# A change to a kernel

A Trainium2 kernel in raw Bass. Each change is traced through the code before it is run; then its result is given, and at the end why.

## The inputs

From the reference program:

~~~python
kernel_name = 'mk_prb_d1_jaxref_r8_953e90'
~~~

The reference program's inputs, by name, type and shape:

~~~text
L0_attn_x: float32 [8, 512, 128]
L0_attn_Wq: float32 [128, 128]
L0_attn_bq: float32 [128]
L0_attn_Wk: float32 [128, 128]
L0_attn_bk: float32 [128]
L0_attn_Wv: float32 [128, 128]
L0_attn_bv: float32 [128]
L0_attn_Wpos: float32 [128, 128]
L0_attn_Wf: float32 [128, 128]
L0_attn_bf: float32 [128]
L0_attn_u: float32 [16, 8]
L0_attn_v: float32 [16, 8]
L0_attn_gamma: float32 [128]
L0_attn_beta: float32 [128]
L0_ffn_W13: float32 [8, 128, 688]
L0_ffn_W2: float32 [8, 344, 128]
L0_ffn_Wr: float32 [128, 8]
~~~

## The kernel

This version passes the check below.

~~~python
from contextlib import ExitStack
import concourse.bass as bass
from concourse import mybir
ALU = mybir.AluOpType
ACT = mybir.ActivationFunctionType
AX = mybir.AxisListType
F32 = mybir.dt.float32
F16 = mybir.dt.float16
ds = bass.ds
P = 128
EPS = 1e-5
TOPK = 2
def build(nc, x, Wq, bq, Wk, bk, Wv, bv, Wpos, Wf, bf, u, v, gamma, beta, W13, W2, Wr, peT, ident, sel, tri, out):
    B, S, D = x.shape
    H, HD = u.shape
    E, F, _ = W2.shape
    T = S // P
    GH = 4
    NG = H // GH
    N = B * NG
    U = GH * T
    FT = -(-F // P)
    FW = [min(P, F - P * f) for f in range(FT)]
    NU = B * E // N
    SCALE = 1.0 / float(D) ** 0.5
    SLOT = P // GH
    assert D == P and S == T * P and SLOT == 4 * HD and NU == 2 and E == 8 and NG == 4
    HIDDEN_AT = {1: (0, 0), 3: (0, 1), 5: (0, 2), 7: (1, 0), 10: (1, 1), 12: (1, 2)}
    DOWN_AT = {0: (1, (0, 1)), 1: (1, (2, 3)), 8: (0, (0, 1)), 9: (0, (2, 3))}
    with ExitStack() as ctx:
        def sb(name, shape, dt=F32):
            return ctx.enter_context(nc.sbuf_tensor(name, shape, dt))
        def sem(name):
            return ctx.enter_context(nc.semaphore(name))
        scratch = nc.dram_tensor("scratch", [GH, S * (S + 1)], F32).ap()
        acc = sb("acc", [P, B, T, D])
        xnT = sb("xnT", [P, 2, B, S], F16)
        quT = sb("quT", [P, 2, B, S], F16)
        qvT = sb("qvT", [P, 2, B, S], F16)
        kT = sb("kT", [P, 2, B, S], F16)
        heads = sb("heads", [P, N, U * HD])
        vv = heads[:, :, :].bitcast(F16).rearrange("p n (c g k d) -> p n c g k d", c=T, g=GH, k=2)
        w13 = sb("w13", [P, 2, E, 2 * F], F16)
        w2 = sb("w2", [P, 2, E, FT, D], F16)
        pall = sb("pall", [P, NG, S], F16)
        idf = sb("idf", [P, P])
        selb = sb("selb", [P, 2, 2, NG, P], F16)
        cw = sb("cw", [P, B * T, E])
        wf_sb = sb("wf_sb", [P, D])
        sums = sb("sums", [P, 2, U])
        rs = sb("rs", [P, U])
        nmax = sb("nmax", [P, U])
        bdr = sb("bdr", [P, GH, T, S])
        bdw = sb("bdw", [P, 2, T, S + 1])
        qus = sb("qus", [P, S], F16)
        qvs = sb("qvs", [P, S], F16)
        ks = sb("ks", [P, S], F16)
        ps = sb("ps", [P, S], F16)
        PTh = sb("PTh", [P, 2, S], F16)
        PTl = sb("PTl", [P, 2, S], F16)
        tmp = sb("tmp", [P, U, HD])
        ob = sb("ob", [P, U * 2 * HD])
        hb = sb("hb", [P, 2, S])
        hh = sb("hh", [P, FT, S], F16)
        hl = sb("hl", [P, FT, S], F16)
        bank = [ctx.enter_context(nc.psum_tensor(f"bank{i}", [P, 512], F32)) for i in range(8)]
        ac_ps, y_ps, bd_ps, tp_ps, x1_ps, x3_ps, misc = bank[0], bank[1], bank[2], bank[3:5], bank[5], bank[6], bank[7]
        bdr_f = bdr[:, :, :, :].rearrange("p a t s -> p (a t s)")
        xn1 = bdr_f[:, 0:2 * S].rearrange("p (r t d) -> p r t d", r=2, t=T)
        xn2 = bdr_f[:, 2 * S:4 * S].rearrange("p (r t d) -> p r t d", r=2, t=T)
        x2T = bdr_f[:, 4 * S:6 * S].rearrange("p (r s) -> p r s", r=2)
        bdw_f = bdw[:, :, :, :].rearrange("p a t s -> p (a t s)")
        wstage = bdw_f[:, 0:2 * 2 * F].rearrange("p (r f) -> p r f", r=2)
        w2stage = bdw_f[:, 4 * F:4 * F + 2 * FT * D].rearrange("p (r f d) -> p r f d", r=2, f=FT)
        Sb_f = bdr_f[:, 6 * S:8 * S]
        wq_sb, wk_sb, wv_sb, wp_sb = (Sb_f[:, i * D:(i + 1) * D] for i in range(4))
        pe_sb = Sb_f[:, 4 * D:4 * D + S]
        Pb_f = bdr_f[:, 8 * S:10 * S]
        rows = Pb_f[0:7, 0:D]
        bv_bc = Pb_f[:, D:2 * D]
        bf_bc = Pb_f[:, 2 * D:3 * D]
        cols = Pb_f[:, 3 * D:3 * D + 8]
        wr_f = Pb_f[:, 3 * D + 8:3 * D + 8 + E]
        mv1 = Pb_f[:, 3 * D + 32:3 * D + 32 + 2 * T].rearrange("p (t k) -> p t k", k=2)
        mv2 = Pb_f[:, 3 * D + 48:3 * D + 48 + 2 * T].rearrange("p (t k) -> p t k", k=2)
        st6 = Pb_f[:, 3 * D + 64:3 * D + 64 + 6 * T].rearrange("p (t k) -> p t k", k=6)
        sd1 = Pb_f[:, 3 * D + 96:3 * D + 96 + T]
        sd2 = Pb_f[:, 3 * D + 104:3 * D + 104 + T]
        rd1 = Pb_f[:, 3 * D + 112:3 * D + 112 + T]
        rd2 = Pb_f[:, 3 * D + 120:3 * D + 120 + T]
        tri_sb = Pb_f[:, 4 * D:4 * D + E * E].rearrange("p (e j) -> p e j", j=E)
        BT = B * T
        lg = Pb_f[:, 5 * D:5 * D + BT * E].rearrange("p (i e) -> p i e", e=E)
        wr_h = qus[:, 0:E]
        wr_l = qus[:, E:2 * E]
        pT_h, pT_l = qvs[:, :], ks[:, :]
        mx = hb[:, 0, 0:BT]
        den = hb[:, 0, 64:64 + BT]
        rden = hb[:, 0, 128:128 + BT]
        rank = hb[:, 1, 0:BT * E].rearrange("p (i e) -> p i e", e=E)
        cmp1 = bdr_f[:, 0:BT * E * E].rearrange("p (i e j) -> p i e j", e=E, j=E)
        cmp2 = bdw_f[:, 0:BT * E * E].rearrange("p (i e j) -> p i e j", e=E, j=E)
        aT = bdr[:, 0, 0:2, :]
        def j_ring(su, f):
            return (FT * su + f) % 2
        def v_part(b, c, k):
            return vv[:, ds(b * NG, NG), c, :, k, :] if not isinstance(b, int) else vv[:, b * NG:(b + 1) * NG, c, :, k, :]
        def v_rows(c):
            return hb[:, 0, c * D:(c + 1) * D].rearrange("p (n g d) -> p n g d", n=NG, g=GH)
        RA = 3
        LT, LL, LV = 2, 3, 4
        names = """v_hi v_lo thi oc ou c_in w_in0 w_in1 x_in w13_hi w13_lo w2_hi w2_lo
            rowsT cols_c cols_s wr_hi wr_lo p_mm p_hi p_lo p_rep p_all mask
            st ag ve sd rd nrm1 st2 ag2 ve2 sd2 rd2 nrm2 accd x1T xhi xlo x2Tm x2Tc qkv qu_hi qv_hi k_hi qu_lo qv_lo k_lo v_c lgm lgc
            route ex selq cwd
            zc qrep krep vrep qus_r ks_r qvs_r ps_r
            ac bd bdev ttr ex_d t te pv rsd oev x13 thd a_d h_d hhi hlo y accs
            met gath fT fTc fy fo""".split()
        s = {n: sem(n) for n in names}
        s_bdw = [sem("bd_written0"), sem("bd_written1")]
        s_bdr = [sem(f"bd_read{g}") for g in range(GH)]
        s_out = sem("out_written")
        s_w = [s["w_in0"], s["w_in1"]]
        NCONST = 17
        block = ctx.enter_context(nc.Block())
        def ge(eng, name, value):
            if isinstance(value, int) and value < 1:
                return
            eng.wait_ge(s[name] if isinstance(name, str) else name, value)
        def met(eng):
            eng.sem_inc(s["met"], 1)
        def hi_lo_terms(n):
            return [(0, 0), (0, 1), (1, 0), (1, 1)][:n]
        @block.sync
        def _(sp):
            sp.dma_start(acc[:, :, :, :].rearrange("p b t d -> p b (t d)"),
                         x.rearrange("b (p t) d -> p b (t d)", t=T)).then_inc(s["x_in"], 16)
            for r, a in enumerate((bq, bk, u, v, gamma, beta)):
                a1 = a.rearrange("h d -> (h d)") if len(a.shape) == 2 else a
                sp.dma_start(rows[r:r + 1, :], a1.rearrange("(a d) -> a d", a=1)).then_inc(s["c_in"], 16)
            sp.dma_start(rows[6:7, :], bq.rearrange("(a d) -> a d", a=1)).then_inc(s["c_in"], 16)
            for dst, a in ((wq_sb, Wq), (wk_sb, Wk), (wv_sb, Wv), (wp_sb, Wpos), (wf_sb[:, :], Wf), (wr_f, Wr),
                           (pe_sb, peT), (idf[:, :], ident), (selb[:, :, :, :, :], sel)):
                sp.dma_start(dst, a).then_inc(s["c_in"], 16)
            sp.dma_start(bv_bc, bv.partition_broadcast(P)).then_inc(s["c_in"], 16)
            sp.dma_start(bf_bc, bf.partition_broadcast(P)).then_inc(s["c_in"], 16)
            sp.dma_start(tri_sb.rearrange("p e j -> p (e j)"), tri.partition_broadcast(P)).then_inc(s["mask"], 16)
            for e in range(E):
                r = e % 2
                ge(sp, "w2_lo", e - 1)
                sp.dma_start(wstage[:, r, :], W13[e]).then_inc(s_w[r], 16)
                sp.dma_start(w2stage[:, r, 0:FT - 1, :],
                             W2[e, 0:(FT - 1) * P, :].rearrange("(f p) d -> p f d", p=P)).then_inc(s_w[r], 16)
                sp.dma_start(w2stage[0:FW[-1], r, FT - 1, :], W2[e, (FT - 1) * P:F, :]).then_inc(s_w[r], 16)
            def write_scores(n, g):
                ge(sp, "bdev", U * n + T * (g + 1))
                met(sp)
                if not isinstance(n, int) or n > 0:
                    ge(sp, s_bdr[g], 16 * n)
                    met(sp)
                sp.dma_start(scratch[g].rearrange("(p w) -> p w", p=P),
                             bdw[:, g % 2, :, :].rearrange("p t s -> p (t s)")).then_inc(s_bdw[g % 2], 16)
            def read_scores(n, g):
                ge(sp, s_bdw[g % 2], 16 * (2 * n + g // 2 + 1))
                met(sp)
                ge(sp, "t", U * (n - 1) + T * (g + 1))
                met(sp)
                sp.dma_start(bdr[:, g, :, :].rearrange("p t s -> p (t s)"),
                             scratch[g, S:S * (S + 1)].rearrange("(p w) -> p w", p=P)).then_inc(s_bdr[g], 16)
            ge(sp, "w2_lo", E)
            for g in range(GH):
                write_scores(0, g)
            ge(sp, "cwd", 1)
            for g in range(RA):
                read_scores(0, g)
            def body(n, last):
                for g in range(GH):
                    if g + RA < GH:
                        read_scores(n, g + RA)
                    elif not last:
                        read_scores(n + 1, g + RA - GH)
                    if not last:
                        write_scores(n + 1, g)
            body(0, False)
            with sp.Fori(1, N - 1) as n:
                body(n, False)
            body(N - 1, True)
            with sp.Fori(0, B) as b:
                sp.wait_ge(s["fo"], b + 1)
                met(sp)
                sp.dma_start(out[ds(b, 1)].rearrange("a (p t) d -> p (a t d)", t=T),
                             acc[:, ds(b, 1), :, :].rearrange("p a t d -> p (a t d)")).then_inc(s_out, 16)
            sp.wait_ge(s_out, 16 * B)
        @block.gpsimd
        def _(pool):
            for e in range(E):
                r = e % 2
                pool.wait_ge(s_w[r], 48 * (e // 2 + 1))
                pool.tensor_copy(w13[:, 0, e, :], wstage[:, r, :]).then_inc(s["w13_hi"], 1)
                pool.tensor_copy(w2[:, 0, e, 0:FT - 1, :], w2stage[:, r, 0:FT - 1, :]).then_inc(s["w2_hi"], 1)
                pool.tensor_copy(w2[0:FW[-1], 0, e, FT - 1, :], w2stage[0:FW[-1], r, FT - 1, :]).then_inc(s["w2_hi"], 1)
                pool.wait_ge(s["w13_hi"], e + 1)
                pool.tensor_tensor(w13[:, 1, e, :], wstage[:, r, :], w13[:, 0, e, :], ALU.subtract).then_inc(s["w13_lo"], 1)
                pool.wait_ge(s["w2_hi"], 2 * e + 2)
                pool.tensor_tensor(w2[:, 1, e, 0:FT - 1, :], w2stage[:, r, 0:FT - 1, :], w2[:, 0, e, 0:FT - 1, :],
                                   ALU.subtract)
                pool.wait_ge(s["w13_lo"], e + 1)
                pool.tensor_tensor(w2[0:FW[-1], 1, e, FT - 1, :], w2stage[0:FW[-1], r, FT - 1, :],
                                   w2[0:FW[-1], 0, e, FT - 1, :], ALU.subtract).then_inc(s["w2_lo"], 1)
            for b in range(B):
                pool.wait_ge(s["nrm1"], b + 1)
                pool.tensor_tensor(acc[:, b, :, :], acc[:, b, :, :],
                                   bf_bc.unsqueeze(1).broadcast_to([P, T, D]), ALU.add).then_inc(s["accd"], 1)
            pool.wait_ge(s["cwd"], 1)
            pool.memset(bdw[:, :, :, 0:1], 0.0).then_inc(s["zc"], 1)
            def split_hidden(n, su, f):
                j = NU * FT * n + FT * su + f
                w = FW[f]
                ge(pool, "h_d", j + 1)
                ge(pool, "y", T * (NU * n + su))
                met(pool)
                pool.tensor_copy(hh[0:w, f, :], hb[0:w, j_ring(su, f), :]).then_inc(s["hhi"], 1)
                ge(pool, "hhi", j + 1)
                pool.tensor_tensor(hl[0:w, f, :], hb[0:w, j_ring(su, f), :], hh[0:w, f, :], ALU.subtract).then_inc(s["hlo"], 1)
            def norm_heads(n):
                ge(pool, "oc", n + 1)
                o = ob[:, :].rearrange("p (i k d) -> p i k d", k=2, d=HD)
                pool.tensor_tensor(tmp[:, :, :], o[:, :, 0, :], o[:, :, 1, :], ALU.add).then_inc(s["ou"], 1)
                ge(pool, "ou", n + 1)
                out_n = heads[:, ds(n, 1), :].rearrange("p a m -> p (a m)").rearrange("p (i d) -> p i d", d=HD)
                pool.tensor_tensor(out_n, tmp[:, :, :], rs[:, :].unsqueeze(2).broadcast_to([P, U, HD]),
                                   ALU.mult).then_inc(s["oev"], 1)
            def body(n, first):
                for i in range(U):
                    if i in HIDDEN_AT:
                        split_hidden(n, *HIDDEN_AT[i])
                    if i == LV and not first:
                        norm_heads(n - 1)
            body(0, True)
            with pool.Fori(1, N) as n:
                body(n, False)
            norm_heads(N - 1)
            def gather_heads(b, r):
                pool.wait_ge(s["oev"], N)
                ge(pool, "fT", b - r)
                met(pool)
                dst = (Pb_f if r else Sb_f)[:, 0:T * D].rearrange("p (t n m) -> p n t m", t=T, n=NG)
                for n in range(NG):
                    src = heads[:, ds(b * NG + n, 1), :].rearrange("p a m -> p (a m)")
                    ins = pool.tensor_copy(dst[:, n].rearrange("p t (g d) -> p t g d", d=HD),
                                           src.rearrange("p (g t d) -> p t g d", g=GH, t=T))
                ins.then_inc(s["gath"], 1)
            gather_heads(0, 0)
            gather_heads(1, 1)
            with pool.Fori(1, B // 2) as i:
                for r in range(2):
                    gather_heads(2 * i + r, r)
        @block.scalar
        def _(act):
            act.wait_ge(s["rowsT"], 1)
            act.activation(cols[:, 0:6], misc[:, 0:6], ACT.Copy).then_inc(s["cols_c"], 1)
            act.wait_ge(s["p_mm"], 1)
            act.activation(pT_h, bank[2][:, :], ACT.Copy).then_inc(s["p_hi"], 1)
            for g in range(NG):
                act.wait_ge(s["p_rep"], g + 1)
                act.activation(pall[:, g, :], bank[3 + g % 2][:, :], ACT.Copy).then_inc(s["p_all"], 1)
            act.wait_ge(s["cols_s"], 2)
            def batch(b, r):
                act.wait_ge(s["ve"], b + 1)
                act.activation(sd1, sd1, ACT.Sqrt).then_inc(s["sd"], 1)
                act.wait_ge(s["ve2"], b + 1)
                act.activation(sd2, sd2, ACT.Sqrt).then_inc(s["sd2"], 1)
                act.wait_ge(s["x1T"], b + 1)
                act.activation(xnT[:, 0, ds(b, 1), :].rearrange("p a s -> p (a s)"), bank[0][:, :],
                               ACT.Copy).then_inc(s["xhi"], 1)
                act.wait_ge(s["x2Tm"], b + 1)
                act.activation(x2T[:, r, :].rearrange("p (q t) -> p q t", t=T),
                               bank[1][:, :].rearrange("p (t q) -> p q t", t=T),
                               ACT.Identity, bias=cols[:, 5:6], scale=cols[:, 4:5]).then_inc(s["x2Tc"], 1)
                act.wait_ge(s["qkv"], 3 * b + 1)
                act.activation(quT[:, 0, ds(b, 1), :].rearrange("p a s -> p (a s)"), bank[3][:, :], ACT.Identity,
                               bias=cols[:, 6:7]).then_inc(s["qu_hi"], 1)
                act.activation(qvT[:, 0, ds(b, 1), :].rearrange("p a s -> p (a s)"), bank[3][:, :], ACT.Identity,
                               bias=cols[:, 7:8]).then_inc(s["qv_hi"], 1)
                act.wait_ge(s["qkv"], 3 * b + 2)
                act.activation(kT[:, 0, ds(b, 1), :].rearrange("p a s -> p (a s)"), bank[4][:, :], ACT.Identity,
                               bias=cols[:, 1:2]).then_inc(s["k_hi"], 1)
                for c in range(T):
                    act.wait_ge(s["v_c"], b + 1)
                    ins = act.activation(v_part(b, c, 0), v_rows(c), ACT.Copy)
                ins.then_inc(s["v_hi"], 1)
            batch(0, 0)
            batch(1, 1)
            with act.Fori(1, B // 2) as i:
                for r in range(2):
                    batch(2 * i + r, r)
            act.wait_ge(s["route"], 1)
            act.activation(lg, lg, ACT.Exp).then_inc(s["ex"], 1)
            def evac_qv(n):
                ge(act, "qrep", n + 1)
                act.activation(qvs[:, :].rearrange("p (t q) -> p t q", t=T),
                               bd_ps[:, :].rearrange("p (q t) -> p t q", t=T), ACT.Copy).then_inc(s["qvs_r"], 1)
            def evac_k(n):
                ge(act, "krep", n + 1)
                act.activation(ks[:, :], x3_ps[:, :], ACT.Copy).then_inc(s["ks_r"], 1)
            def evac_scores(n, i):
                g, t = divmod(i, T)
                if t == 0:
                    ge(act, s_bdw[g % 2], 16 * (2 * n + g // 2))
                ge(act, "bd", U * n + i + 1)
                act.activation(bdw[:, g % 2, t, 1:S + 1], bd_ps[:, :], ACT.Copy).then_inc(s["bdev"], 1)
            def softmax_exp(n, i):
                k = U * n + i
                ge(act, "ttr", k + 1)
                e = bdr[:, i // T, i % T, :]
                act.activation(e, e, ACT.Exp, bias=nmax[:, i:i + 1], scale=-1.0,
                               accum_out=sums[:, ds(n % 2, 1), i:i + 1].rearrange("p a b -> p (a b)")).then_inc(s["ex_d"], 1)
            def evac_hi(n, i):
                k = U * n + i
                ge(act, "t", k + 1)
                ge(act, "pv", k - 1)
                act.activation(PTh[:, i % 2, :], tp_ps[i % 2][:, :], ACT.Copy).then_inc(s["thi"], 1)
            def gate(n, su, f):
                j = NU * FT * n + FT * su + f
                w = FW[f]
                ge(act, "x13", j + 1)
                ge(act, "hlo", j - 1)
                act.activation(hb[0:w, j_ring(su, f), :], x1_ps[0:w, :], ACT.Tanh, scale=0.5).then_inc(s["thd"], 1)
            def body(n, first, last, ahead=True):
                for i in range(U):
                    if not last:
                        evac_scores(n + 1, i)
                    if i == U - 1 and not last:
                        evac_k(n + 1)
                        if ahead:
                            evac_qv(n + 2)
                    if i - 1 in HIDDEN_AT:
                        gate(n, *HIDDEN_AT[i - 1])
                    softmax_exp(n, i)
                    if i >= LT:
                        evac_hi(n, i - LT)
                    elif not first:
                        evac_hi(n - 1, U + i - LT)
            act.wait_ge(s["zc"], 1)
            evac_qv(0)
            for i in range(U):
                evac_scores(0, i)
            evac_k(0)
            evac_qv(1)
            body(0, True, False)
            with act.Fori(1, N - 2) as n:
                body(n, False, False)
            body(N - 2, False, False, ahead=False)
            body(N - 1, False, True)
            for i in range(U - LT, U):
                evac_hi(N - 1, i)
            def evac_heads(b, r):
                ge(act, "fT", b + 1)
                ge(act, "fy", b - r)
                act.activation(aT[:, r, :], bank[0][:, :], ACT.Copy).then_inc(s["fTc"], 1)
            evac_heads(0, 0)
            evac_heads(1, 1)
            with act.Fori(1, B // 2) as i:
                for r in range(2):
                    evac_heads(2 * i + r, r)
        @block.tensor
        def _(pe):
            pe.wait_ge(s["c_in"], 16 * 18)
            pe.transpose(misc[:, 0:7], rows, idf[0:7, 0:7]).then_inc(s["rowsT"], 1)
            pe.matmul(bank[2][:, :], wp_sb, pe_sb, start=True, stop=True).then_inc(s["p_mm"], 1)
            pe.wait_ge(s["p_hi"], 1)
            pe.wait_ge(s["p_lo"], 1)
            for g in range(NG):
                ge(pe, "p_all", g - 1)
                for part, src in enumerate((pT_h, pT_l)):
                    mm = pe.matmul(bank[3 + g % 2][:, :], selb[:, 1, part, g, :], src, start=(part == 0), stop=(part == 1))
                mm.then_inc(s["p_rep"], 1)
            pe.wait_ge(s["p_all"], NG)
            pe.wait_ge(s["wr_lo"], 1)
            def batch(b, r):
                pe.wait_ge(s["nrm1"], b + 1)
                ge(pe, "xlo", b)
                for t in range(T):
                    mm = pe.transpose(bank[0][:, t * P:(t + 1) * P], xn1[:, r, t, :],
                                      idf[:, :])
                mm.then_inc(s["x1T"], 1)
                pe.wait_ge(s["nrm2"], b + 1)
                ge(pe, "x2Tc", b)
                for t in range(T):
                    mm = pe.transpose(bank[1][:, t * P:(t + 1) * P], xn2[:, r, t, :],
                                      idf[:, :])
                mm.then_inc(s["x2Tm"], 1)
                pe.wait_ge(s["x2Tc"], b + 1)
                xt = x2T[:, r, :]
                ge(pe, "qv_lo", b)
                pe.matmul(bank[3][:, :], wq_sb, xt, start=True, stop=True).then_inc(s["qkv"], 1)
                ge(pe, "k_lo", b)
                pe.matmul(bank[4][:, :], wk_sb, xt, start=True, stop=True).then_inc(s["qkv"], 1)
                ge(pe, "v_c", b)
                for c in range(T):
                    mm = pe.matmul(bank[5][:, c * D:(c + 1) * D],
                                   x2T[:, r, c * P:(c + 1) * P], wv_sb, start=True, stop=True)
                mm.then_inc(s["qkv"], 1)
                pe.wait_ge(s["xlo"], b + 1)
                terms = hi_lo_terms(4)
                for t in range(T):
                    for m, (a, w) in enumerate(terms):
                        mm = pe.matmul(misc[:, ds((b * T + t) * E, E)],
                                       xnT[:, a, ds(b, 1), t * P:(t + 1) * P].rearrange("p a s -> p (a s)"),
                                       wr_l if w else wr_h, start=(m == 0), stop=(m == 3))
                mm.then_inc(s["lgm"], 1)
            batch(0, 0)
            batch(1, 1)
            with pe.Fori(1, B // 2) as i:
                for r in range(2):
                    batch(2 * i + r, r)
            pe.wait_ge(s["lgc"], 1)
            pe.wait_ge(s["v_lo"], B)
            pe.wait_ge(s["k_lo"], B)
            pe.wait_ge(s["qv_lo"], B)
            pe.wait_ge(s["w2_lo"], E)
            def replicate(dst, src, pattern, n):
                for part in range(2):
                    mm = pe.matmul(dst[:, :], selb[:, pattern, part, ds(n % NG, 1), :].rearrange("p a m -> p (a m)"),
                                   src[:, part, ds(n // NG, 1), :].rearrange("p a s -> p (a s)"),
                                   start=(part == 0), stop=(part == 1))
                return mm
            def rep_qv(n):
                if not isinstance(n, int) or n > 0:
                    ge(pe, "bdev", U * n)
                replicate(bd_ps, qvT, 0, n).then_inc(s["qrep"], 1)
            def rep_qu_k(n):
                if not isinstance(n, int) or n > 0:
                    ge(pe, "h_d", NU * FT * n)
                replicate(x1_ps, quT, 0, n).then_inc(s["vrep"], 1)
                replicate(x3_ps, kT, 1, n).then_inc(s["krep"], 1)
            def position_scores(n, i):
                g, t = divmod(i, T)
                if i == 0:
                    ge(pe, "qvs_r", n + 1)
                    ge(pe, "ps_r", n + 1)
                ge(pe, "bdev", U * n + i)
                r = slice(SLOT * g, SLOT * (g + 1))
                pe.matmul(bd_ps[:, :], qvs[r, t * P:(t + 1) * P], ps[r, :], start=True, stop=True).then_inc(s["bd"], 1)
            def content_scores(n, i):
                g, t = divmod(i, T)
                if i == 0:
                    ge(pe, "qus_r", n + 1)
                    ge(pe, "ks_r", n + 1)
                ge(pe, "ttr", U * n + i)
                r = slice(SLOT * g, SLOT * (g + 1))
                pe.matmul(ac_ps[:, :], qus[r, t * P:(t + 1) * P], ks[r, :], start=True, stop=True).then_inc(s["ac"], 1)
            def transposes(n, i):
                k = U * n + i
                ge(pe, "ex_d", k + 1)
                ge(pe, "te", k - 1)
                for c in range(T):
                    mm = pe.transpose(tp_ps[i % 2][:, c * P:(c + 1) * P], bdr[:, i // T, i % T, c * P:(c + 1) * P], idf[:, :])
                mm.then_inc(s["t"], 1)
            def weighted_v(n, i):
                g, t = divmod(i, T)
                k = U * n + i
                ge(pe, "te", k + 1)
                if i == 0:
                    ge(pe, "oc", n)
                steps = [(c, pt) for c in range(T) for pt in (PTh, PTl)]
                for m, (c, pt) in enumerate(steps):
                    mm = pe.matmul(misc[:, i * 2 * HD:(i + 1) * 2 * HD], pt[:, i % 2, c * P:(c + 1) * P],
                                   vv[:, ds(n, 1), c, g, :, :].rearrange("p a k d -> p (a k d)"),
                                   start=(m == 0), stop=(m == len(steps) - 1))
                mm.then_inc(s["pv"], 1)
            def hidden(n, su, f):
                j = NU * FT * n + FT * su + f
                w = FW[f]
                ge(pe, "h_d", j)
                e, b = n // NG, NU * (n % NG) + su
                for dst, o in ((x1_ps, 0), (x3_ps, F)):
                    for m, (wp, xp) in enumerate(hi_lo_terms(3)):
                        mm = pe.matmul(dst[0:w, :],
                                       w13[:, wp, ds(e, 1), o + P * f:o + P * f + w].rearrange("p a m -> p (a m)"),
                                       xnT[:, xp, ds(b, 1), :].rearrange("p a s -> p (a s)"),
                                       start=(m == 0), stop=(m == 2))
                mm.then_inc(s["x13"], 1)
            def down(n, su, t):
                y = T * (NU * n + su) + t
                e = n // NG
                if t == 0:
                    ge(pe, "hlo", FT * (NU * n + su) + FT)
                    ge(pe, "accs", T * (NU * n + su))
                o = t * D
                steps = [(f, hp, wp) for f in range(FT) for hp, wp in hi_lo_terms(3)]
                for m, (f, hp, wp) in enumerate(steps):
                    w = FW[f]
                    h = (hl if hp else hh)[0:w, f, t * P:(t + 1) * P]
                    mm = pe.matmul(y_ps[:, o:o + D], h, w2[0:w, wp, ds(e, 1), f, :].rearrange("p a d -> p (a d)"),
                                   start=(m == 0), stop=(m == len(steps) - 1))
                mm.then_inc(s["y"], 1)
            def body(n, first, last, ahead=True):
                for i in range(U):
                    content_scores(n, i)
                    if not last:
                        position_scores(n + 1, i)
                    if i == U - 1 and not last:
                        rep_qu_k(n + 1)
                        if ahead:
                            rep_qv(n + 2)
                    if i >= LV:
                        weighted_v(n, i - LV)
                    elif not first:
                        weighted_v(n - 1, U + i - LV)
                    if i >= LT:
                        transposes(n, i - LT)
                    elif not first:
                        transposes(n - 1, U + i - LT)
                    if i in HIDDEN_AT:
                        hidden(n, *HIDDEN_AT[i])
                    su, tiles = DOWN_AT.get(i, (0, ()))
                    for t in tiles:
                        if not (su and first):
                            down(n - su, su, t)
            rep_qv(0)
            for i in range(U):
                position_scores(0, i)
            rep_qu_k(0)
            rep_qv(1)
            body(0, True, False)
            with pe.Fori(1, N - 2) as n:
                body(n, False, False)
            body(N - 2, False, False, ahead=False)
            body(N - 1, False, True)
            for i in range(U, U + LV):
                weighted_v(N - 1, i - LV)
                if i - LT < U:
                    transposes(N - 1, i - LT)
            for t in range(T):
                down(N - 1, 1, t)
            pe.wait_ge(s["oev"], N)
            pe.wait_ge(s["accs"], N * NU * T)
            def project(b, r):
                pe.wait_ge(s["gath"], b + 1)
                ge(pe, "fTc", b)
                for t in range(T):
                    mm = pe.transpose(bank[0][:, t * P:(t + 1) * P], Sb_f[:, t * D:(t + 1) * D] if r == 0 else
                                      Pb_f[:, t * D:(t + 1) * D], idf[:, :])
                mm.then_inc(s["fT"], 1)
                pe.wait_ge(s["fTc"], b + 1)
                ge(pe, "fo", b)
                for t in range(T):
                    mm = pe.matmul(bank[2][:, t * D:(t + 1) * D], aT[:, r, t * P:(t + 1) * P], wf_sb[:, :],
                                   start=True, stop=True)
                mm.then_inc(s["fy"], 1)
            project(0, 0)
            project(1, 1)
            with pe.Fori(1, B // 2) as i:
                for r in range(2):
                    project(2 * i + r, r)
        @block.vector
        def _(dve):
            V = nc.vector
            dve.wait_ge(s["cols_c"], 1)
            V.tensor_tensor(cols[:, 6:7], cols[:, 0:1], cols[:, 2:3], ALU.add).then_inc(s["cols_s"], 1)
            V.tensor_tensor(cols[:, 7:8], cols[:, 0:1], cols[:, 3:4], ALU.add).then_inc(s["cols_s"], 1)
            V.tensor_copy(wr_h, wr_f).then_inc(s["wr_hi"], 1)
            dve.wait_ge(s["wr_hi"], 1)
            V.tensor_tensor(wr_l, wr_f, wr_h, ALU.subtract).then_inc(s["wr_lo"], 1)
            dve.wait_ge(s["p_hi"], 1)
            V.tensor_tensor(pT_l, bank[2][:, :], pT_h, ALU.subtract).then_inc(s["p_lo"], 1)
            dve.wait_ge(s["cols_s"], 2)
            dve.wait_ge(s["x_in"], 16)
            def norm_rows(b, src, dst, mv, sd, rd, s_st, s_ag, s_ve, s_sd, s_rd, s_nrm):
                ge(dve, s_ag, T * b)
                for t in range(T):
                    V.bn_stats(st6[:, t, :], src(t)).then_inc(s[s_st], 1)
                for t in range(T):
                    dve.wait_ge(s[s_st], T * b + t + 1)
                    met(dve)
                    V.bn_aggr(mv[:, t, :], st6[:, t, :]).then_inc(s[s_ag], 1)
                dve.wait_ge(s[s_ag], T * (b + 1))
                V.tensor_scalar(sd, mv[:, :, 1], EPS, None, ALU.add).then_inc(s[s_ve], 1)
                dve.wait_ge(s[s_sd], b + 1)
                V.reciprocal(rd, sd).then_inc(s[s_rd], 1)
                dve.wait_ge(s[s_rd], b + 1)
                for t in range(T):
                    ins = V.tensor_scalar(dst(t), src(t), mv[:, t, 0:1], rd[:, t:t + 1], ALU.subtract, ALU.mult)
                ins.then_inc(s[s_nrm], 1)
            def batch(b, ring):
                def tile_of(a, r):
                    return lambda t: a[:, r, t, :] if isinstance(r, int) else \
                        a[:, ds(r, 1), t, :].rearrange("p a d -> p (a d)")
                norm_rows(b, tile_of(acc, b), tile_of(xn1, ring), mv1, sd1, rd1, "st", "ag", "ve", "sd", "rd", "nrm1")
                dve.wait_ge(s["nrm1"], b + 1)
                norm_rows(b, tile_of(xn1, ring), tile_of(xn2, ring), mv2, sd2, rd2, "st2", "ag2", "ve2", "sd2", "rd2",
                          "nrm2")
                def low(name, dst, src, hi, bias, after, count):
                    dve.wait_ge(s[after], count)
                    one = lambda a: a[:, ds(b, 1), :].rearrange("p a s -> p (a s)")
                    if bias is None:
                        V.tensor_tensor(one(dst), src, one(hi), ALU.subtract).then_inc(s[name], 1)
                    else:
                        V.scalar_tensor_tensor(out=one(dst), in0=src, scalar=bias, in1=one(hi), op0=ALU.add,
                                               op1=ALU.subtract).then_inc(s[name], 1)
                low("xlo", xnT[:, 1], bank[0][:, :], xnT[:, 0], None, "xhi", b + 1)
                low("qu_lo", quT[:, 1], bank[3][:, :], quT[:, 0], cols[:, 6:7], "qv_hi", b + 1)
                low("qv_lo", qvT[:, 1], bank[3][:, :], qvT[:, 0], cols[:, 7:8], "qv_hi", b + 1)
                low("k_lo", kT[:, 1], bank[4][:, :], kT[:, 0], cols[:, 1:2], "k_hi", b + 1)
                dve.wait_ge(s["qkv"], 3 * b + 3)
                ge(dve, "v_lo", b)
                V.tensor_tensor(hb[:, 0, :].rearrange("p (c d) -> p c d", c=T),
                                bank[5][:, :].rearrange("p (c d) -> p c d", c=T),
                                bv_bc.unsqueeze(1).broadcast_to([P, T, D]), ALU.add).then_inc(s["v_c"], 1)
                dve.wait_ge(s["v_hi"], b + 1)
                for c in range(T):
                    ins = V.tensor_tensor(v_part(b, c, 1), v_rows(c), v_part(b, c, 0), ALU.subtract)
                ins.then_inc(s["v_lo"], 1)
            batch(0, 0)
            batch(1, 1)
            with dve.Fori(1, B // 2) as i:
                for r in range(2):
                    batch(2 * i + r, r)
            chain = [0]
            def step(ins):
                ins.then_inc(s["selq"], 1)
                chain[0] += 1
                dve.wait_ge(s["selq"], chain[0])
            dve.wait_ge(s["lgm"], B)
            dve.wait_ge(s["mask"], 16)
            V.tensor_copy(lg, misc[:, 0:BT * E].rearrange("p (i e) -> p i e", e=E)).then_inc(s["lgc"], 1)
            dve.wait_ge(s["lgc"], 1)
            step(V.tensor_reduce(mx, lg, AX.X, ALU.max))
            V.tensor_tensor(lg, lg, mx.unsqueeze(2).broadcast_to([P, BT, E]), ALU.subtract).then_inc(s["route"], 1)
            dve.wait_ge(s["ex"], 1)
            dve.wait_ge(s["w2_lo"], E)
            pj = lg.unsqueeze(2).broadcast_to([P, BT, E, E])
            pi = lg.unsqueeze(3).broadcast_to([P, BT, E, E])
            step(V.tensor_tensor(cmp1, pj, pi, ALU.is_gt))
            step(V.tensor_tensor(cmp2, pj, pi, ALU.is_equal))
            step(V.tensor_tensor(cmp2, cmp2, tri_sb.unsqueeze(1).broadcast_to([P, BT, E, E]), ALU.mult))
            step(V.tensor_tensor(cmp1, cmp1, cmp2, ALU.add))
            step(V.tensor_reduce(rank, cmp1, AX.X, ALU.add))
            step(V.tensor_scalar(rank, rank, float(TOPK), 0.5, ALU.is_lt, ALU.mult))
            step(V.tensor_tensor(rank, rank, lg, ALU.mult))
            step(V.tensor_reduce(den, rank, AX.X, ALU.add))
            step(V.tensor_scalar(den, den, 2.0, None, ALU.mult))
            step(V.reciprocal(rden, den))
            V.tensor_tensor(cw[:, :, :], rank, rden.unsqueeze(2).broadcast_to([P, BT, E]), ALU.mult).then_inc(s["cwd"], 1)
            dve.wait_ge(s["accd"], B)
            dve.wait_ge(s["cwd"], 1)
            def evac_qu(n):
                ge(dve, "vrep", n + 1)
                V.tensor_copy(qus[:, :].rearrange("p (t q) -> p t q", t=T),
                              x1_ps[:, :].rearrange("p (q t) -> p t q", t=T)).then_inc(s["qus_r"], 1)
            def add_scores(n, i):
                g, t = divmod(i, T)
                k = U * n + i
                ge(dve, "ac", k + 1)
                if t == 0:
                    ge(dve, s_bdr[g], 16 * (n + 1))
                ge(dve, "ex_d", k - U + 1) if not isinstance(n, int) or n > 0 else None
                met(dve)
                V.tensor_tensor_reduce(out=bdr[:, g, t, :], in0=ac_ps[:, :], in1=bdr[:, g, t, :],
                                       scale=-SCALE, scalar=3.0e38, op0=ALU.add, op1=ALU.min,
                                       accum_out=nmax[:, i:i + 1]).then_inc(s["ttr"], 1)
            def evac_T(n, i):
                k = U * n + i
                ge(dve, "thi", k + 1)
                ge(dve, "pv", k - 1)
                V.tensor_tensor(PTl[:, i % 2, :], tp_ps[i % 2][:, :], PTh[:, i % 2, :], ALU.subtract).then_inc(s["te"], 1)
            def evac_out(n):
                ge(dve, "pv", U * (n + 1))
                ge(dve, "oev", n)
                V.tensor_copy(ob[:, :], misc[:, 0:U * 2 * HD])
                V.reciprocal(rs[:, :], sums[:, ds(n % 2, 1), :].rearrange("p a i -> p (a i)")).then_inc(s["oc"], 1)
            def copy_p(n):
                ge(dve, "p_all", NG)
                if not isinstance(n, int) or n > 0:
                    ge(dve, "bd", U * n)
                V.tensor_copy(ps[:, :], pall[:, ds(n % NG, 1), :].rearrange("p a s -> p (a s)")).then_inc(s["ps_r"], 1)
            def hidden(n, su, f):
                j = NU * FT * n + FT * su + f
                w = FW[f]
                ge(dve, "thd", j + 1)
                h = hb[0:w, j_ring(su, f), :]
                V.scalar_tensor_tensor(out=h, in0=h, scalar=1.0, in1=x1_ps[0:w, :], op0=ALU.add,
                                       op1=ALU.mult).then_inc(s["a_d"], 1)
                ge(dve, "a_d", j + 1)
                V.tensor_tensor(h, h, x3_ps[0:w, :], ALU.mult).then_inc(s["h_d"], 1)
            def add_expert(n, su, t):
                y = T * (NU * n + su) + t
                e, b = n // NG, NU * (n % NG) + su
                ge(dve, "y", T * (NU * n + su + 1))
                ge(dve, "accs", T * (NU * n + su))
                a = acc[:, ds(b, 1), t, :].rearrange("p a d -> p (a d)")
                V.scalar_tensor_tensor(out=a, in0=y_ps[:, t * D:(t + 1) * D],
                                       scalar=cw[:, ds(b * T + t, 1), ds(e, 1)].rearrange("p a e -> p (a e)"),
                                       in1=a, op0=ALU.mult, op1=ALU.add).then_inc(s["accs"], 1)
            def add_experts(n, i, first):
                su, tiles = DOWN_AT.get(i, (0, ()))
                if T - 1 in tiles and not (su and first):
                    for t in range(T):
                        add_expert(n - su, su, t)
            def body(n, first, last, ahead=True):
                for i in range(U + 1):
                    if i < U:
                        if i == LV and not first:
                            evac_out(n - 1)
                        add_scores(n, i)
                        if i == U - 1 and not last:
                            evac_qu(n + 1)
                            if ahead:
                                copy_p(n + 2)
                        if i >= LL:
                            evac_T(n, i - LL)
                        elif not first:
                            evac_T(n - 1, U + i - LL)
                    if i - 1 in HIDDEN_AT:
                        hidden(n, *HIDDEN_AT[i - 1])
                    add_experts(n, i - 1, first)
            copy_p(0)
            evac_qu(0)
            copy_p(1)
            body(0, True, False)
            with dve.Fori(1, N - 2) as n:
                body(n, False, False)
            body(N - 2, False, False, ahead=False)
            body(N - 1, False, True)
            for i in range(U - LL, U):
                evac_T(N - 1, i)
            evac_out(N - 1)
            for t in range(T):
                add_expert(N - 1, 1, t)
            with dve.Fori(0, B) as b:
                dve.wait_ge(s["fy"], b + 1)
                a = acc[:, ds(b, 1), :, :].rearrange("p a t d -> p (a t d)")
                V.tensor_tensor(a, a, bank[2][:, :], ALU.add).then_inc(s["fo"], 1)
_INS = ['L0_attn_x', 'L0_attn_Wq', 'L0_attn_bq', 'L0_attn_Wk', 'L0_attn_bk', 'L0_attn_Wv', 'L0_attn_bv',
        'L0_attn_Wpos', 'L0_attn_Wf', 'L0_attn_bf', 'L0_attn_u', 'L0_attn_v', 'L0_attn_gamma', 'L0_attn_beta',
        'L0_ffn_W13', 'L0_ffn_W2', 'L0_ffn_Wr']
def shape_constants(S, D, H, HD, E):
    import numpy as np
    pos = np.arange(S, dtype=np.float32)
    inv_freq = (np.float32(1.0) / np.power(np.float32(10000.0), np.arange(0.0, D, 2.0, dtype=np.float32) / np.float32(D)))
    angles = pos[:, None] * inv_freq[None, :].astype(np.float32)
    pe = np.zeros((S, D), np.float32)
    pe[:, 0::2] = np.sin(angles)
    pe[:, 1::2] = np.cos(angles)
    sel = np.zeros((H, HD, 2, 2, H // 4, 4, 4, HD), np.float16)
    for h in range(H):
        for d in range(HD):
            for pattern, parts in enumerate(((0, 0, 1, 1), (0, 1, 0, 1))):
                for copy, part in enumerate(parts):
                    sel[h, d, pattern, part, h // 4, h % 4, copy, d] = 1.0
    tri = np.tril(np.ones((E, E), np.float32), -1)
    return {
        "peT": np.ascontiguousarray(pe.T), "ident": np.eye(128, dtype=np.float32),
        "sel": sel.reshape(H * HD, 2, 2, H // 4, 128), "tri": tri.reshape(-1),
    }
def kernel(**inputs):
    import numpy as _np
    import concourse.bacc as _bacc
    from concourse import mybir as _mybir
    from concourse.bass_utils import run_bass_kernel_spmd as _run
    nc = _bacc.Bacc("TRN2", target_bir_lowering=False, num_devices=1)
    arrays, args = {}, []
    given = {n: _np.ascontiguousarray(inputs[n]) for n in _INS}
    B, S, D = given['L0_attn_x'].shape
    H, HD = given['L0_attn_u'].shape
    E = given['L0_ffn_Wr'].shape[1]
    given.update(shape_constants(S, D, H, HD, E))
    for name, a in given.items():
        arrays[f"in_{name}_dram"] = a
        args.append(nc.dram_tensor(f"in_{name}_dram", a.shape, _mybir.dt.from_np(a.dtype), kind="ExternalInput").ap())
    args.append(nc.dram_tensor("out_0_dram", (B, S, D), F32, kind="ExternalOutput").ap())
    build(nc, *args)
    r = _run(nc, [arrays], core_ids=[0])
    return r.results[0]["out_0_dram"]
~~~

## The check

Each version is built for the chip and then run in the instruction-level simulator with its race detector on. The run must end, and the outputs must be finite and agree with the reference within bounds. A version can fail by a data race, a semaphore race, a deadlock, NaN or inf, wrong values, a read of memory that it has not written, or a refusal by the build. The simulator fills memory that was never written with NaN and refuses most reads of bytes that still belong to an earlier tile.

## Change 1, to the kernel above

~~~diff
--- before.py
+++ after.py
@@ -25,8 +25,9 @@
     SCALE = 1.0 / float(D) ** 0.5
     SLOT = P // GH
     assert D == P and S == T * P and SLOT == 4 * HD and NU == 2 and E == 8 and NG == 4
-    HIDDEN_AT = {1: (0, 0), 3: (0, 1), 5: (0, 2), 7: (1, 0), 10: (1, 1), 12: (1, 2)}
-    DOWN_AT = {0: (1, (0, 1)), 1: (1, (2, 3)), 8: (0, (0, 1)), 9: (0, (2, 3))}
+    GATE_AT = {0: (0, 0), 4: (0, 1), 6: (0, 2), 8: (1, 0), 12: (1, 1), 14: (1, 2)}
+    LINEAR_AT = {i + 1: st for i, st in GATE_AT.items()}
+    DOWN_AT = {2: (1, (0, 1)), 3: (1, (2, 3)), 10: (0, (0, 1)), 11: (0, (2, 3))}
     with ExitStack() as ctx:
         def sb(name, shape, dt=F32):
             return ctx.enter_context(nc.sbuf_tensor(name, shape, dt))
@@ -114,7 +115,7 @@
             st ag ve sd rd nrm1 st2 ag2 ve2 sd2 rd2 nrm2 accd x1T xhi xlo x2Tm x2Tc qkv qu_hi qv_hi k_hi qu_lo qv_lo k_lo v_c lgm lgc
             route ex selq cwd
             zc qrep krep vrep qus_r ks_r qvs_r ps_r
-            ac bd bdev ttr ex_d t te pv rsd oev x13 thd a_d h_d hhi hlo y accs
+            ac bd bdev ttr ex_d t te pv rsd oev x1d x3d thd a_d h_d hhi hlo y accs
             met gath fT fTc fy fo""".split()
         s = {n: sem(n) for n in names}
         s_bdw = [sem("bd_written0"), sem("bd_written1")]
@@ -232,8 +233,8 @@
                                    ALU.mult).then_inc(s["oev"], 1)
             def body(n, first):
                 for i in range(U):
-                    if i in HIDDEN_AT:
-                        split_hidden(n, *HIDDEN_AT[i])
+                    if i in GATE_AT:
+                        split_hidden(n, *GATE_AT[i])
                     if i == LV and not first:
                         norm_heads(n - 1)
             body(0, True)
@@ -302,7 +303,7 @@
                                bd_ps[:, :].rearrange("p (q t) -> p t q", t=T), ACT.Copy).then_inc(s["qvs_r"], 1)
             def evac_k(n):
                 ge(act, "krep", n + 1)
-                act.activation(ks[:, :], x3_ps[:, :], ACT.Copy).then_inc(s["ks_r"], 1)
+                act.activation(ks[:, :], tp_ps[0][:, :], ACT.Copy).then_inc(s["ks_r"], 1)
             def evac_scores(n, i):
                 g, t = divmod(i, T)
                 if t == 0:
@@ -323,7 +324,7 @@
             def gate(n, su, f):
                 j = NU * FT * n + FT * su + f
                 w = FW[f]
-                ge(act, "x13", j + 1)
+                ge(act, "x1d", j + 1)
                 ge(act, "hlo", j - 1)
                 act.activation(hb[0:w, j_ring(su, f), :], x1_ps[0:w, :], ACT.Tanh, scale=0.5).then_inc(s["thd"], 1)
             def body(n, first, last, ahead=True):
@@ -334,8 +335,8 @@
                         evac_k(n + 1)
                         if ahead:
                             evac_qv(n + 2)
-                    if i - 1 in HIDDEN_AT:
-                        gate(n, *HIDDEN_AT[i - 1])
+                    if i - 1 in GATE_AT:
+                        gate(n, *GATE_AT[i - 1])
                     softmax_exp(n, i)
                     if i >= LT:
                         evac_hi(n, i - LT)
@@ -429,11 +430,14 @@
                 if not isinstance(n, int) or n > 0:
                     ge(pe, "bdev", U * n)
                 replicate(bd_ps, qvT, 0, n).then_inc(s["qrep"], 1)
-            def rep_qu_k(n):
+            def rep_qu(n):
                 if not isinstance(n, int) or n > 0:
-                    ge(pe, "h_d", NU * FT * n)
-                replicate(x1_ps, quT, 0, n).then_inc(s["vrep"], 1)
-                replicate(x3_ps, kT, 1, n).then_inc(s["krep"], 1)
+                    ge(pe, "accs", T * (NU * n - 1))
+                replicate(y_ps, quT, 0, n).then_inc(s["vrep"], 1)
+            def rep_k(n):
+                if not isinstance(n, int) or n > 0:
+                    ge(pe, "te", U * n - LT - LV + LL)
+                replicate(tp_ps[0], kT, 1, n).then_inc(s["krep"], 1)
             def position_scores(n, i):
                 g, t = divmod(i, T)
                 if i == 0:
@@ -454,6 +458,8 @@
                 k = U * n + i
                 ge(pe, "ex_d", k + 1)
                 ge(pe, "te", k - 1)
+                if i == U - LT:
+                    ge(pe, "ks_r", n + 2) if not isinstance(n, int) or n < N - 1 else None
                 for c in range(T):
                     mm = pe.transpose(tp_ps[i % 2][:, c * P:(c + 1) * P], bdr[:, i // T, i % T, c * P:(c + 1) * P], idf[:, :])
                 mm.then_inc(s["t"], 1)
@@ -469,24 +475,25 @@
                                    vv[:, ds(n, 1), c, g, :, :].rearrange("p a k d -> p (a k d)"),
                                    start=(m == 0), stop=(m == len(steps) - 1))
                 mm.then_inc(s["pv"], 1)
-            def hidden(n, su, f):
+            def hidden(n, su, f, linear):
                 j = NU * FT * n + FT * su + f
                 w = FW[f]
-                ge(pe, "h_d", j)
+                dst, o, free, done = (x3_ps, F, "h_d", "x3d") if linear else (x1_ps, 0, "a_d", "x1d")
+                ge(pe, free, j)
                 e, b = n // NG, NU * (n % NG) + su
-                for dst, o in ((x1_ps, 0), (x3_ps, F)):
-                    for m, (wp, xp) in enumerate(hi_lo_terms(3)):
-                        mm = pe.matmul(dst[0:w, :],
-                                       w13[:, wp, ds(e, 1), o + P * f:o + P * f + w].rearrange("p a m -> p (a m)"),
-                                       xnT[:, xp, ds(b, 1), :].rearrange("p a s -> p (a s)"),
-                                       start=(m == 0), stop=(m == 2))
-                mm.then_inc(s["x13"], 1)
+                for m, (wp, xp) in enumerate(hi_lo_terms(3)):
+                    mm = pe.matmul(dst[0:w, :],
+                                   w13[:, wp, ds(e, 1), o + P * f:o + P * f + w].rearrange("p a m -> p (a m)"),
+                                   xnT[:, xp, ds(b, 1), :].rearrange("p a s -> p (a s)"),
+                                   start=(m == 0), stop=(m == 2))
+                mm.then_inc(s[done], 1)
             def down(n, su, t):
                 y = T * (NU * n + su) + t
                 e = n // NG
                 if t == 0:
                     ge(pe, "hlo", FT * (NU * n + su) + FT)
                     ge(pe, "accs", T * (NU * n + su))
+                    ge(pe, "qus_r", N if isinstance(n, int) and n + su >= N else n + su + 1)
                 o = t * D
                 steps = [(f, hp, wp) for f in range(FT) for hp, wp in hi_lo_terms(3)]
                 for m, (f, hp, wp) in enumerate(steps):
@@ -501,9 +508,10 @@
                     if not last:
                         position_scores(n + 1, i)
                     if i == U - 1 and not last:
-                        rep_qu_k(n + 1)
+                        rep_qu(n + 1)
                         if ahead:
                             rep_qv(n + 2)
+                        rep_k(n + 1)
                     if i >= LV:
                         weighted_v(n, i - LV)
                     elif not first:
@@ -512,8 +520,10 @@
                         transposes(n, i - LT)
                     elif not first:
                         transposes(n - 1, U + i - LT)
-                    if i in HIDDEN_AT:
-                        hidden(n, *HIDDEN_AT[i])
+                    if i in GATE_AT:
+                        hidden(n, *GATE_AT[i], linear=False)
+                    if i in LINEAR_AT:
+                        hidden(n, *LINEAR_AT[i], linear=True)
                     su, tiles = DOWN_AT.get(i, (0, ()))
                     for t in tiles:
                         if not (su and first):
@@ -521,7 +531,8 @@
             rep_qv(0)
             for i in range(U):
                 position_scores(0, i)
-            rep_qu_k(0)
+            rep_qu(0)
+            rep_k(0)
             rep_qv(1)
             body(0, True, False)
             with pe.Fori(1, N - 2) as n:
@@ -648,7 +659,7 @@
             def evac_qu(n):
                 ge(dve, "vrep", n + 1)
                 V.tensor_copy(qus[:, :].rearrange("p (t q) -> p t q", t=T),
-                              x1_ps[:, :].rearrange("p (q t) -> p t q", t=T)).then_inc(s["qus_r"], 1)
+                              y_ps[:, :].rearrange("p (q t) -> p t q", t=T)).then_inc(s["qus_r"], 1)
             def add_scores(n, i):
                 g, t = divmod(i, T)
                 k = U * n + i
@@ -675,14 +686,19 @@
                 if not isinstance(n, int) or n > 0:
                     ge(dve, "bd", U * n)
                 V.tensor_copy(ps[:, :], pall[:, ds(n % NG, 1), :].rearrange("p a s -> p (a s)")).then_inc(s["ps_r"], 1)
-            def hidden(n, su, f):
+            def silu2(n, su, f):
                 j = NU * FT * n + FT * su + f
                 w = FW[f]
                 ge(dve, "thd", j + 1)
                 h = hb[0:w, j_ring(su, f), :]
                 V.scalar_tensor_tensor(out=h, in0=h, scalar=1.0, in1=x1_ps[0:w, :], op0=ALU.add,
                                        op1=ALU.mult).then_inc(s["a_d"], 1)
+            def times_linear(n, su, f):
+                j = NU * FT * n + FT * su + f
+                w = FW[f]
+                ge(dve, "x3d", j + 1)
                 ge(dve, "a_d", j + 1)
+                h = hb[0:w, j_ring(su, f), :]
                 V.tensor_tensor(h, h, x3_ps[0:w, :], ALU.mult).then_inc(s["h_d"], 1)
             def add_expert(n, su, t):
                 y = T * (NU * n + su) + t
@@ -699,7 +715,7 @@
                     for t in range(T):
                         add_expert(n - su, su, t)
             def body(n, first, last, ahead=True):
-                for i in range(U + 1):
+                for i in range(U):
                     if i < U:
                         if i == LV and not first:
                             evac_out(n - 1)
@@ -712,8 +728,12 @@
                             evac_T(n, i - LL)
                         elif not first:
                             evac_T(n - 1, U + i - LL)
-                    if i - 1 in HIDDEN_AT:
-                        hidden(n, *HIDDEN_AT[i - 1])
+                    if i - 1 in GATE_AT:
+                        silu2(n, *GATE_AT[i - 1])
+                    if i - 1 in LINEAR_AT:
+                        times_linear(n, *LINEAR_AT[i - 1])
+                    if i == 0 and not first:
+                        times_linear(n - 1, *LINEAR_AT[U - 1])
                     add_experts(n, i - 1, first)
             copy_p(0)
             evac_qu(0)
@@ -725,6 +745,7 @@
             body(N - 1, False, True)
             for i in range(U - LL, U):
                 evac_T(N - 1, i)
+            times_linear(N - 1, *LINEAR_AT[U - 1])
             evac_out(N - 1)
             for t in range(T):
                 add_expert(N - 1, 1, t)
~~~

### Trace

1. Hunks in order.
 - Tables: `GATE_AT` {0,4,6,8,12,14}, `LINEAR_AT` {1,5,7,9,13,15}, `DOWN_AT` {2,3,10,11}.
 - Semaphores: `x13` becomes `x1d` and `x3d`.
 - Pool: `split_hidden` is placed at GATE_AT.
 - ACT: `evac_k` reads `tp_ps[0]` (bank3); `gate` waits `x1d` and sits at i-1 in GATE_AT.
 - PE: `rep_qu` writes y_ps (bank1) after `accs`; `rep_k` writes bank3 after `te`; `transposes` waits `ks_r` at i=14; `hidden` is split in two; `down` waits `qus_r`; the body order changes.
 - DVE: `evac_qu` reads y_ps; `hidden` becomes `silu2` and `times_linear`; the loop runs to U; a carry-over is done at i=0 and after the last body.

 Constants: T=4, U=16, S=512, FT=3, NU=2, so six hidden units per n; B*4=N, NU=B*8/N=2.

2. Unit order. j=6n+3su+f gives GATE_AT 0→0, 4→1, 6→2, 8→3, 12→4, 14→5. LINEAR_AT[15]=(1,2) is `LINEAR_AT[U - 1]`. On DVE, silu2 runs at i=1,5,7,9,13,15 and times_linear at i=2,6,8,10,14, then i=0 of n+1. j=5 of n is multiplied before j=0 of n+1 gets silu2 at i=1. The count order is kept on every engine.

3. Bank 5 (x1). PE gate matmul j waits `ge(pe, "a_d", j)`: silu2 of j-1 is done, which follows tanh j-1 through `thd`. Both readers are released. First use after the prologue: x1 was last read as bank[5] by v_c, and PE waited `v_lo` B. Bank 6 (x3): linear j waits h_d ≥ j, so times_linear j-1 is done. x3 no longer carries k. Closed by those two waits.

4. hb ring, index j%2 since (3su+f)%2 and 6n is even. gate j waits hlo ≥ j-1, that is the split of j-2 is done. silu2 j and times_linear j are chained through `thd` and `a_d`. split j waits h_d ≥ j+1. The counts follow the slots.

5. hh/hl. split_hidden (su,f) waits y ≥ 4(2n+su), so the previous su's downs are complete. PE issues down su=1 of n-1 at i=2,3 of n. Pool's split of n j=0 waits y ≥ 8n, reached at i=3 of body n. Does anything before that on PE need this split? Linear j=1 at i=5 waits h_d ≥ 6n+1, from DVE; gate j=1 on ACT waits hlo ≥ 6n; gate j=2 (i=7) waits hlo ≥ 6n+1, after y. su=1: split j=3 waits y ≥ 4(2n+1), reached by PE at i=10,11, and those downs wait hlo ≥ 3(2n+1)=6n+3, the split of j=2, whose h_d comes at DVE i=8. Gate j=4 on ACT sits at i=13 and needs hlo ≥ 6n+3. Gate j=5 at i=15 needs hlo ≥ 6n+4, after y at 11. No cycle there.

6. down(n-1,1,0) at i=2 of n: hlo ≥ 6(n-1)+6=6n. The split of j=5 needs times_linear on DVE i=0 of n, which needs x3d of j=5, issued by PE at i=15 of n-1. DVE at i=0: add_scores(n,0) comes first, needing ac 16n+1, which PE issues at i=0 of n after ttr ≥ 16n. Pool order at n-1, i=14 split(5), then body n i=0 split(0): h_d j=5 precedes it. norm_heads(n-1) at Pool i=LV=4 sits after split(0) (i=0), before split(1) also at 4? In the Pool body, GATE_AT at i=4 runs split(1) first, then norm_heads. split(0) needs y ≥ 8n, PE i=3. split(1) needs h_d 6n+2: times_linear at DVE i=6. norm_heads(n-1) therefore waits for DVE i=6 of n. Who waits oev? evac_out(n-1) waits oev ≥ n-1, which is norm_heads(n-2), done in body n-1. PE's `oc` ≥ n in weighted_v(n,0), PE i=4, needs evac_out(n-1) at DVE i=4; its pv ≥ 16n is from PE weighted_v(n-1,15) at i=3. No blocking on norm_heads(n-1) inside n. rs and ob are overwritten only by evac_out(n), after oev n.

7. Does evac_out's pv ≥ 16n deadlock at DVE i=4? PE i=3: content 3, position 3, weighted_v(n-1,15) needs te 16n, evac_T(n-1,15) on DVE at i=1 (U+i-LL=14 at i=1, since LL=3: 13,14,15 at i=0,1,2). At DVE i=2 evac_T(n-1,15) needs thi 16n: ACT i=1 evac_hi(n-1,15), needs t 16n: PE i=1. Fine. Then PE i=2 down waits accs ≥ 4(2(n-1)+1), which is add_expert(n-1,0), at DVE i=12 of n-1, and hlo 6n, and qus_r.

8. qus_r in down: su=1 call is down(n-1,1) in body n, so with its own n'=n-1: n'+su+1=n+1. evac_qu(n) is the (n+1)th and ran at DVE i=15 of n-1. su=0: down(n,0) waits qus_r ≥ n+1, same. For int bodies: final down(N-1,1): n+su=N ≥ N gives N. Body(N-2), su=0: N-1; body(N-1), su=0: N; totals reach N (evac_qu 0..N-1). Good.

9. y_ps before rep_qu(n+1) at i=15 of n: waits accs ≥ 4(2(n+1)-1)=8n+4, which is su=0 of n accumulated, at DVE i=12 (add_experts(n,11)). down(n,1) is not issued until after. add_expert(n,0) at DVE i=12 needs y 8n+4 from PE i=11. Before rep_qu, DVE is at i ≤ 15 without need of it except evac_qu(n+1) at DVE i=15. rep_qu(0) is unguarded: bank[1] last read by ACT x2Tc, PE waited x2Tc B itself. Closed.
 For the middle reader: evac_qu(n+1) writes qus after add_scores(n,15), whose `ac` wait shows all content matmuls finished.

10. bank3 as tp_ps[0]. rep_k(n+1) at i=15, before transposes(n,13), and after transposes(n,12) at i=14. It waits te ≥ 16(n+1)-2-4+3=16n+13, i.e. evac_T(n,12) done, on DVE at i=15. Is ACT's evac_hi(n,12) done too? te follows thi. Good. DVE at i=15: add_scores(n,15), evac_qu(n+1), copy_p(n+2), then evac_T(n,12). copy_p(n+2) waits `bd` ≥ 16(n+2), i.e. position_scores(n+1,15), issued by PE at i=15 before. evac_qu needs rep_qu, issued before rep_k. Good. Also rep_qv(n+2) before rep_k waits bdev 16(n+2): evac_scores(n+1,15) by ACT at i=15, its first act; needs bd and s_bdw, older. Fine.
 evac_T(n,12) needs thi 16n+13: ACT evac_hi(n,12) at ACT i=14, before evac_k at i=15. Good. te of i=12 also needs pv ≥ 16n+11, weighted_v(n,10), PE at i=14. Good.

11. After rep_k: PE i=15 does weighted_v(n,11), needing te 16n+12, then transposes(n,13) into bank4, then at i=0 transposes(n,14) into bank3, gated by ks_r ≥ n+2. evac_k(n+1) is the (n+2)th. ACT i=15: evac_scores, evac_k(n+1) waiting krep n+2, evac_qv, gate(5), softmax. But does PE pass i=15 and reach i=0 of n+1: content_scores(n+1,0) waits ks_r n+2 and qus_r n+2 anyway. transposes(n,15) goes to bank4. For N-1 no wait; rep_k(0) in prologue with bank3's last readers quelled by qv_lo B. For body(0) transposes(0,0) writes bank3 at i=2; evac_k(0) done by content_scores(0,0)'s ks_r ≥ 1. Good. In the Fori body the call transposes(n-1,14) waits n+1 with symbolic n; in body(N-1) transposes(N-2,14) waits N. Final transposes(N-1,14) skipped; in body N-1 no rep_k. Good.

12. Is ACT's gate(5) at i=15 blocked? needs x1d j=5 at PE i=14: a_d ≥ 6n+5, silu2 j=4 at DVE i=13. thd j=4 from ACT i=13, x1d from PE i=12. And hlo ≥ 6n+4: split j=3, which needs y from PE i=11 and h_d. Fine. Gate j=4 at ACT i=13 needs hlo 6n+3. PE linear j=4 (i=13) needs h_d 6n+4: times_linear j=3 at DVE i=10. PE linear j=5 at i=15 needs h_d 6n+5: times_linear j=4 at DVE i=14. PE gate j=0 at i=0 of n+1 needs a_d 6(n+1): silu2 j=5 at DVE i=15, after evac_T(n,12). Fine. ACT gate(n,0) at i=1 needs hlo 6n-1: split j=4, Pool, needs h_d at DVE 14. Fine. PE linear j=0 at i=1 needs h_d 6n: times_linear j=5 at DVE i=0, after add_scores(n,0) and evac_T(n-1,13), which need PE i=0 and i=15 of previous. ACT evac_hi(n-1,13) comes at ... `U + i - LT` gives 14,15 at i=0,1; 13 at i=15. Good.

13. su=1 first trip: DVE at i=0 of `first` skips times_linear and add_experts su=1. add_experts(n,i-1) with T-1 in tiles: tables at 3 and 11, so i=4 and 12. Loop range(U) reaches i-1=14; 15 is not in GATE_AT or DOWN_AT, and LINEAR 15 is carried. At DVE i=4: evac_out(n-1) and add_scores(4), then evac_T(n,1), then add_expert(n-1,1) needing y 8n from PE i=3. split j=5 on Pool is already released by DVE i=0. PE i=3's down has no wait of its own; `hlo`, `accs` and `qus_r` are waited for at i=2. PE i=4 weighted_v(n,0) needs oc n, issued at DVE i=4 before add_expert. Good.

14. Final: PE after body(N-1): weighted_v, transposes, down. DVE tail: evac_T 13,14,15, then times_linear, evac_out (pv 16N), add_expert. PE's last linear at i=15 precedes. split j=5 on Pool sits before norm_heads(N-1). hh write needs y ≥ 4(2(N-1)+1). Good. SP read_scores waits on `t`, and order there is unchanged: t of k increments at the same i.

15. PE ordering versus DVE `te` waits: rep_k stalls PE until DVE i=15, which needs add_scores(n,15): ac 16n+16 issued at PE i=15, s_bdr[3], loaded earlier; ex_d old. silu2 and times_linear at DVE ≤14 use PE ≤14 issues: i=14 times_linear j=4 uses PE i=13. Closed. SP write_scores(n+1,3) depends on bdev of ACT i=15; evac_scores needs bd only.

16. Prologue on DVE: copy_p(0), evac_qu(0), copy_p(1), which waits bd 16; PE: rep_qv(0), positions, rep_qu(0), rep_k(0), rep_qv(1). ACT: evac_k(0) then evac_qv(1), matching. In-body PE order is rep_qu, rep_qv, rep_k while ACT does evac_k then evac_qv: rep_qv needs bdev only, rep_k needs te from DVE, neither needs ACT's later items. Closed.

17. Semaphore race and PSUM rules. rep_k writes both halves with start on the first matmul, so stale bits do not matter. The y_ps groups run one after another. A `ge(pe, "accs", ...)` at n=1 in int form waits 4. Each new semaphore has one incrementing engine: x1d, x3d by PE; a_d, h_d by DVE. times_linear waits a_d for its own-engine read. Transitivity: rep_qu's accs wait covers the y_ps reader; down's qus_r covers evac_qu.

18. Forecast: no fault emerged. The riskiest access is rep_k into bank3 between transposes 12 and 14; `ge(pe, "te", U * n - LT - LV + LL)` and the `ks_r` wait close both sides.

Verdict before the run: it passes the check (chance of passing: 88 in 100).

### Result

The version passed the check.

## Why change 1 passed

A near version deadlocked:

~~~text
DeadlockException: Deadlock detected!
simulate(): machine quiescent with 42 timeline(s) still parked — deadlock:
  core 0 I-1566: parked on SemWait { wait: SyncWait { sync_type: semaphore, id: 185, ant_name: Some("fT"), wait_mode: sem_ge_imm, wait_value: Some(1), wait_reg: None }, receive_overhead_ns: 8 }
  core 0 I-269: parked on SemWait { wait: SyncWait { sync_type: semaphore, id: 188, ant_name: Some("fo"), wait_mode: sem_ge_reg, wait_value: None, wait_reg: Some("SP_tmp_266") }, receive_overhead_ns: 0 }
[cut]
~~~

From that version to this one:

~~~diff
--- before.py
+++ after.py
@@ -494,5 +494,5 @@
                     ge(pe, "hlo", FT * (NU * n + su) + FT)
                     ge(pe, "accs", T * (NU * n + su))
-                    ge(pe, "qus_r", n + su + 1)
+                    ge(pe, "qus_r", N if isinstance(n, int) and n + su >= N else n + su + 1)
                 o = t * D
                 steps = [(f, hp, wp) for f in range(FT) for hp, wp in hi_lo_terms(3)]
~~~

The easiest place to break is the count in the new wait inside `down`. Bank y_ps now also carries the replicated `quT` rows, so `down` must not write it before `evac_qu` has read it; `ge(pe, "qus_r", ...)` orders that. DVE increments `qus_r` once per `evac_qu`, for n = 0 to N - 1, so the total is N.

Inside the bodies the call is `down(n - su, su, t)`, so the value is n + 1, at most N in `body(N - 1)`. The tail calls `down(N - 1, 1, t)`. There the near version's `n + su + 1` is N + 1, an increment that nobody makes. This version's `N if isinstance(n, int) and n + su >= N` caps it at N, which is already met.

The near version's message fits: PE likely stops in the tail `down` and never reaches `project`. A wait for `fT` ≥ 1 therefore stays parked (likely ACT's in `evac_heads`), as does SP's wait on `fo`. The PE entry is not in the printed part of the message. The deciding rule comes from the code: a wait above the total of its increments never ends.

The other shared bank, `tp_ps[0]`, is kept by `te` ≥ 16n + 13 before `rep_k` writes it. The `ks_r` wait before `transposes` number 14 guards its reader; `content_scores` makes PE wait for the same count earlier.

On a chip. No chip run of this version is shown, and a pass in the simulator leaves that open.

The trace in hindsight. The forecast was right. Step 8 decided it: it evaluated the tail call, found that `n+su=N ≥ N gives N`, and matched that to N increments, exactly the point at which the near version deadlocked. Step 7 says "evac_T(n-1,15) on DVE at i=1"; with LL = 3, U + i - LL is 15 at i = 2, which the same step uses later. The other recounted values hold, among them te 16n+13, accs 8n+4 and hlo 6n. The result agrees with the bank3 and y_ps closures of steps 9 to 11 and with the progress arguments of steps 5 to 7, 12 and 15. No step rested on an omitted line.

To carry over. When a wait on a per-iteration semaphore is added to a helper that is also called in a drained tail, evaluate its value at the tail call and compare it with the total number of increments.
